# A change to a kernel

A Trainium2 kernel in raw Bass. Each change is traced through the code before it is run; then its result is given, and at the end why.

## The inputs

From the reference program:

~~~python
kernel_name = 'mk_recurrent_d1_jaxref_r4_ec451e'
_drawn_inputs = setup_inputs
def setup_inputs(seed: int=0):
    np.random.seed(seed)
    _w = jnp.asarray
    def _L0_attn_setup():
        import jax, jax.numpy as jnp
        import numpy as np
        B, S, D = (4, 512, 256)
        key = jax.random.key(seed)
        kx, kq, kk, kv = jax.random.split(key, 4)
        bound = float(np.sqrt(6.0 / (D + D)))
        return {'x': jax.random.normal(kx, (B, S, D), dtype=jnp.float32), 'WQ': jax.random.uniform(kq, (D, D), jnp.float32, -bound, bound), 'WK': jax.random.uniform(kk, (D, D), jnp.float32, -bound, bound), 'WV': jax.random.uniform(kv, (D, D), jnp.float32, -bound, bound)}
    _L0_attn_in = _L0_attn_setup()
    def _L0_ffn_setup():
        import jax, jax.numpy as jnp
        import numpy as np
        E = 8
        G = 4
        LG = 2
        TOPK = 2
        ROUTE_SCALE = 1.0
        def _grouped_mm(x, w, counts):
            counts = counts.astype(jnp.int32)
            if hasattr(jax.lax, 'ragged_dot'):
                return jax.lax.ragged_dot(x, w, counts)
            offs = jnp.cumsum(counts)
            eid = jnp.searchsorted(offs, jnp.arange(x.shape[0]), side='right')
            oh = jax.nn.one_hot(eid, w.shape[0], dtype=x.dtype)
            return jnp.einsum('nd,ne,edh->nh', x, oh, w)
        key = jax.random.key(seed)
        ks = jax.random.split(key, 8)
        bs, slen, dim, hid, shid = (2, 512, 256, 128, 256)
        std = 0.02
        return {'x': jax.random.normal(ks[0], (bs, slen, dim), jnp.float32), 'w_gate': jax.random.normal(ks[1], (E, dim), jnp.float32) * std, 'w1': jax.random.normal(ks[2], (E, dim, hid), jnp.float32) * std, 'w2': jax.random.normal(ks[3], (E, hid, dim), jnp.float32) * std, 'w3': jax.random.normal(ks[4], (E, dim, hid), jnp.float32) * std, 'sw1': jax.random.normal(ks[5], (shid, dim), jnp.float32) * std, 'sw2': jax.random.normal(ks[6], (dim, shid), jnp.float32) * std, 'sw3': jax.random.normal(ks[7], (shid, dim), jnp.float32) * std, 'expert_bias': jnp.zeros((E,), jnp.float32)}
    _L0_ffn_in = _L0_ffn_setup()
    _d = {'L0_attn_x': _L0_attn_in['x'], 'L0_attn_WQ': _L0_attn_in['WQ'], 'L0_attn_WK': _L0_attn_in['WK'], 'L0_attn_WV': _L0_attn_in['WV'], 'L0_ffn_w_gate': _L0_ffn_in['w_gate'], 'L0_ffn_w1': _L0_ffn_in['w1'], 'L0_ffn_w2': _L0_ffn_in['w2'], 'L0_ffn_w3': _L0_ffn_in['w3'], 'L0_ffn_sw1': _L0_ffn_in['sw1'], 'L0_ffn_sw2': _L0_ffn_in['sw2'], 'L0_ffn_sw3': _L0_ffn_in['sw3'], 'L0_ffn_expert_bias': _L0_ffn_in['expert_bias']}
    _x0 = _d['L0_attn_x']
    _d['L0_attn_x'] = jax.random.normal(jax.random.fold_in(jax.random.key(seed), 1), (8, 512, 256), dtype=_x0.dtype)
    del _x0
    return _d
def setup_inputs(seed=0):
    import zlib
    import numpy as np
    out = dict(_drawn_inputs(seed))
    spreads = {'L0_ffn_expert_bias': (0.0, 0.8)}
    factors = {'L0_attn_WQ': 8.0,
     'L0_attn_WK': 8.0,
     'L0_attn_WV': 8.0,
     'L0_ffn_w_gate': 8.0,
     'L0_ffn_w1': 8.0,
     'L0_ffn_w2': 8.0,
     'L0_ffn_w3': 8.0,
     'L0_ffn_sw1': 8.0,
     'L0_ffn_sw2': 8.0,
     'L0_ffn_sw3': 8.0}
    for name, (base, spread) in spreads.items():
        noise = np.random.default_rng([zlib.crc32(name.encode()), seed]).standard_normal(out[name].shape)
        drawn = base * np.exp(spread * noise) if base else spread * noise
        out[name] = jnp.asarray(drawn.astype(out[name].dtype))
    for name, factor in factors.items():
        out[name] = (out[name] * factor).astype(out[name].dtype)
    return out
~~~

## The kernel

This version passes the check below. Parts that the changes do not touch are left out, as marked.

~~~python
from contextlib import ExitStack
import concourse.bass as bass
import concourse.mybir as mybir
F32 = mybir.dt.float32
F32R = mybir.dt.float32r
BF16 = mybir.dt.bfloat16
ALU = mybir.AluOpType
ACT = mybir.ActivationFunctionType
AX = mybir.AxisListType
P = 128
EPS = 1e-5
MASKED = -3.0e38
DROPPED = 1.0e38
def build(nc, x, WQ, WK, WV, w_gate, w1, w2, w3, sw1, sw2, sw3, expert_bias, out):
    B, S, D = x.shape
    E, _, H = w1.shape
    T = S // P
    C = D // P
    NT = B * T
    NTOK = B * S
    VG = D + E
    K = 2
    NR = NT * K
    RB = NR // B
    RG = RB // 2
    PAIRS = E * E
    G = 4
    assert S == 512 and D == 256 and H == P and E == 8 and PAIRS == 64 and RG == 4
    with ExitStack() as ctx:
        def sb(name, shape, dt=F32):
            return ctx.enter_context(nc.sbuf_tensor(name, shape, dt))
        def sem(name):
            return ctx.enter_context(nc.semaphore(name))
        bank = [ctx.enter_context(nc.psum_tensor(f"bank{i}", [P, 512], F32)) for i in range(8)]
        xT_hi_all = sb("xT_hi_all", [P, B, C, S], F32R)
        xT_lo_all = sb("xT_lo_all", [P, B, C, S], F32R)
        attn_all = sb("attn_all", [P, NT, D])
        logits = sb("logits", [P, NT, E])
        ident = sb("ident", [P, P])
# ... lines 40 to 43 left out
        before = sb("before", [P, G, G])
# ... lines 45 to 58 left out
        w13 = sb("w13", [P, 2, E, C, H])
# ... lines 60 to 64 left out
        x_ring = sb("x_ring", [P, 2, T, D])
# ... lines 66 to 76 left out
        XT, VV, QT, PT = 2 * C * S, 2 * 2 * T * VG, 2 * C * S, 2 * 2 * S
        arena = sb("arena", [P, XT + VV + QT + PT], F32R)
        v_ring = arena[:, XT:XT + VV].rearrange("p (r h t d) -> p r h t d", r=2, h=2, t=T)
# ... lines 80 to 100 stand in the diff
        gate = w13_flat[:, 2 * C * S:3 * C * S].rearrange("p (t d) -> p t d", t=T)
        row_silu = w13_flat[:, 3 * C * S:4 * C * S].rearrange("p (g r d) -> p g r d", g=2, r=RG)
        w_rows = sb("w_rows", [P, NR])
# ... lines 104 to 109 stand in the diff
        l_sum = sb("l_sum", [P, NT])
        l_inv = sb("l_inv", [P, NT])
        raw_flat = raw_qkv[:, :, :, :].rearrange("p n c d -> p (n c d)")
        RT = NT * E
        ra, rb, rc, rs = [raw_flat[:, n * RT:(n + 1) * RT].rearrange("p (t e) -> p t e", e=E) for n in range(4)]
        scratch_end = [4 * RT]
        def scratch(n):
            scratch_end[0] += n
            return raw_flat[:, scratch_end[0] - n:scratch_end[0]]
        beats = scratch(T * G * 2 * G).rearrange("p (t g u h) -> p t g u h", t=T, g=G, u=2)
        rank = scratch(T * G).rearrange("p (t g) -> p t g", t=T)
        left = scratch(T * E).rearrange("p (t e) -> p t e", t=T)
        best = scratch(T * E).rearrange("p (t e) -> p t e", t=T)
# ... lines 123 to 128 stand in the diff
        at_or_past = raw_flat[:, 0:NR * (E - 1)].rearrange("p (r e) -> p r e", e=E - 1)
        g_of = raw_flat[:, 2 * RT:2 * RT + NR]
        sum_w, pair_out = raw_flat[:, 0:H], raw_flat[:, H:H + PAIRS]
        names = """x0_half0 x0_half1 w_loaded x_loaded out_stored0 out_stored1 last_stored experts_loaded
            const_part const_ready wq_turned wq_ready wk_ready m_summed m_hi_ready m_ready wvg_hi wvg_ready gate_turned
# ... lines 134 to 140 stand in the diff
            inv_part wqk_loaded sum_ready sum_turned pairs_ready last_tile_done last_gate_done last_gated x6_loaded x7_loaded added6 stored6 x0_hi x0_lo x0_turned gate_loaded x0_part x0_stats x0_var x0_rstd pairs_turned pairs_kept pairs_out spread0 spread1 last_summed bias_loaded""".split()
        s = {n: sem(n) for n in names}
        x_v = x.rearrange("b (t p) d -> b p t d", p=P)
        out_v = out.rearrange("b (t p) d -> b p t d", p=P)
        block = ctx.enter_context(nc.Block())
        LOOP1 = B - 2
# ... lines 147 to 152 stand in the diff
        def _(sp):
            def load_x(b, slot_b):
                sp.dma_start(x_ring[:, slot_b % 2, :, :], x_v[b, :, :, :]).then_inc(s["x_loaded"], 16)
            for half in range(2):
                t2 = slice(2 * half, 2 * half + 2)
                sp.dma_start(x_ring[:, 0, t2, :], x_v[0, :, t2, :]).then_inc(s[f"x0_half{half}"], 16)
            for n, w in enumerate((WQ, WK)):
                sp.dma_start(raw_qkv[:, n, :, :], w.rearrange("(c p) k -> p c k", p=P)).then_inc(s["wqk_loaded"], 16)
            sp.dma_start(raw_qkv[:, 2, :, :], WV.rearrange("(c p) k -> p c k", p=P)).then_inc(s["w_loaded"], 16)
            sp.dma_start(raw_gate[:, :], w_gate).then_inc(s["gate_loaded"], 16)
            sp.dma_start(bias_bc[:, :], expert_bias.unsqueeze(0).to_broadcast([P, E])).then_inc(s["bias_loaded"], 16)
            load_x(1, 1)
            def step(b):
                sp.wait_ge(s["xn_done"], b + 1)
                sp.wait_ge(s["x_loaded"], 16 * b + 16)
                load_x(b + 2, b)
            step(0)
            for n, w in enumerate((sw1, sw3, sw2)):
                sp.dma_start(raw_sw[:, n, :, :], w.rearrange("(c p) k -> p c k", p=P)).then_inc(s["experts_loaded"], 16)
# ... lines 172 to 179 stand in the diff
            def load_pairs(i):
                for g in range(2):
                    if i > 1:
                        sp.wait_ge(s["one_hot_done"], 2 * (i - 1) + g + 1)
                    rows = pairs_dram[i * RB + g * RG:i * RB + (g + 1) * RG, :].rearrange("r p -> (r p)")
                    sp.dma_start(spread[:, g, :], rows.unsqueeze(0).to_broadcast([P, RG * P])).then_inc(s[f"spread{g}"], 16)
            sp.wait_ge(s["pairs_kept"], 1)
            sp.dma_start(pairs_dram, pair_T[:, :]).then_inc(s["pairs_out"], 16)
            sp.wait_ge(s["pairs_out"], 16)
            load_pairs(1)
            load_pairs(2)
            sp.wait_ge(s["x_turned"], C * B)
            sp.dma_start(xn[:, :, :], x_v[sequence(B - 2), :, :, :]).then_inc(s["x6_loaded"], 16)
            sp.wait_ge(s["sw_turned"], 3)
            sp.dma_start(x_last, x_v[0, :, :, :]).then_inc(s["x7_loaded"], 16)
# ... lines 195 to 198 left out
            for half in range(2):
                t2 = slice(2 * half, 2 * half + 2)
                sp.wait_ge(s["added6"], half + 1)
                sp.dma_start(out_v[sequence(B - 2), :, t2, :], xn[:, t2, :]).then_inc(s["stored6"], 16)
            for t in range(T):
                sp.wait_ge(s["last_summed"], t + 1)
# ... lines 205 to 210 left out
        def _(pool):
# ... lines 212 to 261 left out
            def keep_logits(b):
                pool.wait_ge(s["v_lo"], T * (b + 1))
                nc.gpsimd.tensor_tensor(logits[:, bass.ds(b * T, T), :], v_ring[:, b % 2, 0, :, D:VG].bitcast(F32),
                                        v_ring[:, b % 2, 1, :, D:VG].bitcast(F32), ALU.add).then_inc(s["logits_kept"], 1)
            def shift_logits(b):
                tiles = bass.ds(b * T, T)
                pool.wait_ge(s["logits_max"], b + 1)
                nc.gpsimd.tensor_tensor(ra[:, tiles, :], logits[:, tiles, :], l_max[:, tiles].unsqueeze(2).to_broadcast([P, T, E]),
                                        ALU.subtract).then_inc(s["shifted"], 1)
            def score(b):
                tiles = bass.ds(b * T, T)
                pool.wait_ge(s["inv_sum"], b + 1)
                nc.gpsimd.tensor_tensor(rc[:, tiles, :], rb[:, tiles, :], l_inv[:, tiles].unsqueeze(2).to_broadcast([P, T, E]),
                                        ALU.mult).then_inc(s["scored"], 1)
                pool.wait_ge(s["scored"], 3 * b + 1)
                nc.gpsimd.tensor_tensor(rs[:, tiles, :], rc[:, tiles, :], bias_bc[:, :].unsqueeze(1).to_broadcast([P, T, E]),
                                        ALU.add).then_inc(s["scored"], 1)
                pool.wait_ge(s["scored"], 3 * b + 2)
                both = rs[:, tiles, :].rearrange("p t (g u) -> p t g u", u=2)
                nc.gpsimd.tensor_tensor(gs[:, tiles, :], both[:, :, :, 0], both[:, :, :, 1], ALU.add).then_inc(s["scored"], 1)
# ... lines 282 to 287 stand in the diff
                normalise(b + 2, 0)
# ... lines 289 to 296 stand in the diff
            def add_x(i):
                pool.wait_ge(s["gated"], 2 * (i + 1))
                pool.dma_start(x_ring[:, i % 2, :, :], x_v[sequence(i), :, :, :], accum_op=ALU.add).then_inc(s[f"summed{i % 2}"], 16)
# ... lines 300 to 302 left out
        def _(pe):
            def mm(dst, lhsT, rhs, start, stop, **kw):
                return nc.tensor.matmul(dst, lhsT, rhs, start=start, stop=stop, skip_group_check=True, **kw)
# ... lines 306 to 323 left out
            sc_bank, pt_bank, pv_bank, v_bank, x_bank = bank[0:2], bank[2:4], bank[4], bank[5], bank[6:8]
            first_v_banks = [bank[0], bank[1], bank[2], bank[3]]
            x0_bank = [[bank[6], bank[7]], [bank[4], bank[5]]]
            def turn_x0():
                for t in range(T):
                    if t < T - 1:
                        pe.wait_ge(s["xn0_tiles"], t + 1)
                    else:
                        pe.wait_ge(s["xn_done"], 1)
# ... lines 333 to 338 left out
            def turn_x(b, c):
                pe.wait_ge(s["xn_done"], b + 1)
                if b > 0:
                    pe.wait_ge(s["q_lo"], C * b)
                for t in range(T):
                    ins = nc.tensor.transpose(x_bank[c][:, t * P:(t + 1) * P], xn[:, t, c * P:(c + 1) * P], ident[:, :])
                ins.then_inc(s["x_turned"], 1)
# ... lines 346 to 351 stand in the diff
                        pe.wait_ge(s["x0_lo"], C)
                else:
                    pe.wait_ge(s["v_lo"], T * b + t)
# ... lines 355 to 363 left out
            def scores(b, i):
                if i == 0:
                    pe.wait_ge(s["q_lo"], C * (b + 1))
                if i >= 2 or b > 0:
                    pe.wait_ge(s["exp_done"], T * b + i - 1)
                else:
                    pe.wait_ge(s["v_lo"], i + 1)
                n = (i + 1) * P
                tok = slice(i * P, n)
                dst = sc_bank[i % 2][:, 0:n]
                split_products(dst, [(qT[:, 0, c, tok], qT[:, 1, c, tok], xT_hi_all[:, b, c, 0:n], xT_lo_all[:, b, c, 0:n])
                                     for c in range(C)]).then_inc(s["scores_done"], 1)
            def turn_probs(b, i):
                pe.wait_ge(s["exp_done"], T * b + i + 1)
                if i >= 2 or b > 0:
                    pe.wait_ge(s["pT_lo"], T * b + i - 1)
                else:
                    pe.wait_ge(s["v_lo"], 2 + i + 1)
                for j in range(i + 1):
                    ins = nc.tensor.transpose(pt_bank[i % 2][:, j * P:(j + 1) * P], probs[:, i % 2, j * P:(j + 1) * P], ident[:, :])
                ins.then_inc(s["p_turned"], 1)
            def weigh(b, i):
                pe.wait_ge(s["pT_lo"], T * b + i + 1)
                if i > 0 or b > 0:
                    pe.wait_ge(s["attn_kept"], T * b + i)
                split_products(pv_bank[:, 0:D], [(pT[:, i % 2, 0, j * P:(j + 1) * P], pT[:, i % 2, 1, j * P:(j + 1) * P],
                                                  v_ring[:, b % 2, 0, j, 0:D], v_ring[:, b % 2, 1, j, 0:D])
                                                 for j in range(i + 1)]).then_inc(s["pv_done"], 1)
# ... lines 392 to 406 left out
            values(0, 2)
            pe.wait_ge(s["m_ready"], 1)
# ... lines 409 to 414 stand in the diff
                turn_x(p, 0)
# ... lines 416 to 421 stand in the diff
                values(p, 0)
                weigh(b, 0)
                queries(p, 0)
                turn_probs(b, 2)
                values(p, 1)
                queries(p, 1)
                weigh(b, 1)
                values(p, 2)
                turn_probs(b, 3)
                weigh(b, 2)
                values(p, 3)
                weigh(b, 3)
            step(0)
            for b in range(1, LOOP1):
                step(b)
            step(B - 2)
            b = B - 1
            sw_bank = [x_bank[0], x_bank[1], v_bank]
            def turn_sw(n):
                if n == 0:
                    pe.wait_ge(s["experts_loaded"], 16 * 6)
                pe.wait_ge(*((s["q_lo"], C * B) if n < 2 else (s["v_lo"], T * B)))
                for kc in range(C):
                    for dc in range(C):
# ... lines 446 to 479 stand in the diff
                if i > 0:
                    pe.wait_ge(s["h_mult_done"], C * i + hc - (C - 1))
                hid = slice(hc * P, (hc + 1) * P)
                split_products(dst[hc][:, :], [(swT[:, 0, w, c, hid], swT[:, 1, w, c, hid], xT_hi_all[:, b, c, :], xT_lo_all[:, b, c, :])
                                               for c in range(C)]).then_inc(s[done], 1)
            def routed_out():
                mm(o_bank[:, 0:D], zero_bf[:, 0:P], zero_bf[:, :], True, False)
                pe.wait_ge(s["pairs_ready"], 1)
# ... lines 488 to 493 left out
            def shared_out(i, half):
                if half == 0:
                    pe.wait_ge(s["h_lo"], C * (i + 1))
# ... lines 497 to 501 left out
            def turn_pairs():
                mm(acc_bank[0:NR, 3 * P:4 * P], pair_rows[:, :], ident_bf[:, :], True, True).then_inc(s["pairs_turned"], 1)
            def spread_pairs(g):
                if g == 1:
                    pe.wait_ge(s["one_hot_done"], g)
                for j in range(RG):
                    r = g * RG + j
                    ins = mm(bc_bank[:, j * P:(j + 1) * P], pair_rows[:, r:r + 1].to_broadcast([P, P]), ident_bf[:, :], True, True)
                ins.then_inc(s["bc_done"], 1)
            def gather(i, g):
                pe.wait_ge(s["one_hot_done"], 2 * i + g + 1)
# ... lines 513 to 519 stand in the diff
                pe.wait_ge(s["pair_one_hot_done"], 2 * i + g + 1)
                for j in range(RG):
# ... lines 522 to 558 stand in the diff
                gather(i, 0)
                hidden(i, 1, 0, h1_bank, "h1_done")
                shared_out(i - 1, 1)
                gather(i, 1)
                hidden(i, 1, 1, h3_bank, "h3_done")
# ... lines 564 to 579 left out
            pe.wait_ge(s["sum_ready"], 1)
            nc.tensor.transpose(bc_bank[:, 0:PAIRS], sum_w[0:PAIRS, :], ident[0:PAIRS, 0:PAIRS]).then_inc(s["sum_turned"], 1)
# ... lines 582 to 588 left out
        def _(act):
            sc_bank, pt_bank, pv_bank, v_bank, x_bank = bank[0:2], bank[2:4], bank[4], bank[5], bank[6:8]
            first_v_banks = [bank[0], bank[1], bank[2], bank[3]]
            def copy(dst, src, scale=1.0):
                return nc.scalar.activation(dst, src, ACT.Copy, scale=scale)
# ... lines 594 to 619 left out
            def p_high(b, i):
# ... lines 621 to 624 left out
                copy(pT[:, i % 2, 0, 0:n], pt_bank[i % 2][:, 0:n]).then_inc(s["pT_hi"], 1)
            def keep_attn(b, i):
                act.wait_ge(s["pv_done"], T * b + i + 1)
                act.wait_ge(s["inv_done"], T * b + i + 1)
                copy(attn_all[:, b * T + i, :], pv_bank[:, 0:D], scale=row_inv[:, i:i + 1]).then_inc(s["attn_kept"], 1)
# ... lines 630 to 634 left out
            copy(WVG_hi[:, :, 0:D], raw_qkv[:, 2, :, :]).then_inc(s["wvg_hi"], 1)
# ... lines 636 to 638 left out
            copy(probs[:, 0, :], bank[0][:, :]).then_inc(s["wq_ready"], 1)
# ... lines 640 to 642 left out
            copy(WVG_hi[:, :, D:VG], bank[2][:, 0:C * E].rearrange("p (c e) -> p c e", c=C)).then_inc(s["wvg_hi"], 1)
            act.wait_ge(s["m_summed"], 1)
            copy(M_hi[:, :, :].rearrange("p c d -> p (c d)"), bank[3][:, :], scale=D ** -0.5).then_inc(s["m_hi_ready"], 1)
            v_high(0, 0)
            v_high(0, 1)
            v_high(0, 2)
# ... lines 649 to 654 stand in the diff
                x_high(p, 0)
                soft(b, 1)
# ... lines 657 to 662 stand in the diff
                keep_attn(b, 0)
                q_high(p, 0)
                v_high(p, 1)
                p_high(b, 2)
                soft(b, 3)
                q_high(p, 1)
# ... lines 669 to 676 stand in the diff
                step(b)
            step(B - 2)
            b = B - 1
            sw_bank = [x_bank[0], x_bank[1], v_bank]
            def sw_high(n):
                act.wait_ge(s["sw_turned"], n + 1)
                copy(swT[:, 0, n, :, :].rearrange("p c d -> p (c d)"), sw_bank[n][:, :]).then_inc(s["sw_hi"], 1)
            soft(b, 0)
            soft(b, 1)
            exp_logits(b)
            p_high(b, 0)
# ... lines 688 to 694 left out
            sw_high(2)
# ... lines 696 to 706 stand in the diff
                if i > 0:
                    act.wait_ge(s["h_mult_done"], C * i + hc - (C - 1))
                nc.scalar.activation(h_silu[:, hc, :], h1_bank[hc][:, :], ACT.Silu).then_inc(s["h_silu_done"], 1)
            def h_high(i, hc):
                act.wait_ge(s["h_mult_done"], C * i + hc + 1)
                if i > 0:
                    act.wait_ge(s["o_done"], 2 * i)
                copy(hT[:, 0, hc, :], h_full[:, hc, :]).then_inc(s["h_hi"], 1)
            def silu_rows(i, g):
                act.wait_ge(s["route"], ROUTED)
# ... lines 717 to 731 left out
            def silu_out(i, half):
                act.wait_ge(s["o_done"], 2 * i + half + 1)
                if isinstance(i, int) and i < 2:
                    act.wait_ge(s["xn_done"], B - 1 + i)
                else:
                    act.wait_ge(s[f"out_stored{i % 2}"], 16 * (i // 2))
                to = x_ring[:, i % 2, :, :]
# ... lines 739 to 752 stand in the diff
                silu_out(i - 1, 0)
                silu_rows(i, 0)
                rows_high(i, 0)
                silu_hidden(i, 1)
# ... lines 757 to 774 left out
            for t, src in enumerate((o_bank, acc_bank, g_bank, bc_bank)):
                act.wait_ge(s["last_tile_done"], t + 1)
                nc.scalar.activation(gate[:, t, :], src[:, 0:D], ACT.Silu).then_inc(s["last_gate_done"], 1)
        @block.vector
        def _(dve):
            sc_bank, pt_bank, pv_bank, v_bank, x_bank = bank[0:2], bank[2:4], bank[4], bank[5], bank[6:8]
            first_v_banks = [bank[0], bank[1], bank[2], bank[3]]
            def low(dst, src, high):
                return nc.vector.tensor_tensor(dst, src, high.bitcast(F32), ALU.subtract)
# ... lines 784 to 856 left out
            def route(b, k):
                dve.wait_ge(s["route"], 2 + ROUTE * b + k)
                tiles = bass.ds(b * T, T)
                sums, scores = gs[:, tiles, :], rs[:, tiles, :]
                expert = 0 if k < 12 else 1
                if k == 0:
                    dve.wait_ge(s["scored"], 3 * (b + 1))
                if k < 2:
                    ins = nc.vector.tensor_tensor(beats[:, :, :, k, :], sums.unsqueeze(2).to_broadcast([P, T, G, G]),
                                                  sums.unsqueeze(3).to_broadcast([P, T, G, G]), (ALU.is_gt, ALU.is_equal)[k])
                elif k == 2:
                    ins = nc.vector.tensor_tensor(beats[:, :, :, 1, :], beats[:, :, :, 1, :],
                                                  before[:, :, :].unsqueeze(1).to_broadcast([P, T, G, G]), ALU.mult)
                elif k == 3:
                    ins = nc.vector.tensor_reduce(rank, beats.rearrange("p t g u h -> p t g (u h)"), AX.X, ALU.add)
                elif k == 4:
                    ins = nc.vector.tensor_scalar(rank, rank, 2.0, -DROPPED, ALU.is_ge, ALU.mult)
                elif k == 5:
                    ins = nc.vector.tensor_tensor(left.rearrange("p t (g u) -> p t g u", u=2), scores.rearrange("p t (g u) -> p t g u", u=2),
                                                  rank.unsqueeze(3).to_broadcast([P, T, G, 2]), ALU.add)
                elif k in (6, 12):
                    ins = nc.vector.tensor_reduce(largest, left, AX.X, ALU.max)
                elif k in (7, 13):
                    ins = nc.vector.tensor_tensor(best, left, largest.unsqueeze(2).to_broadcast([P, T, E]), ALU.is_equal)
                elif k in (8, 14):
                    ins = nc.vector.scalar_tensor_tensor(out=best, in0=best, scalar=-8.0, in1=iota_e[:, :].unsqueeze(1).to_broadcast([P, T, E]),
                                                         op0=ALU.mult, op1=ALU.add)
                elif k in (9, 15):
                    ins = nc.vector.tensor_reduce(e_of[:, tiles, expert], best, AX.X, ALU.min)
                elif k in (10, 16):
                    ins = nc.vector.tensor_tensor(picked[:, :, expert, :], iota_em[:, :].unsqueeze(1).to_broadcast([P, T, E]),
                                                  e_of[:, tiles, expert:expert + 1].to_broadcast([P, T, E]), ALU.is_equal)
                elif k == 11:
                    ins = nc.vector.scalar_tensor_tensor(out=left, in0=picked[:, :, 0, :], scalar=-DROPPED, in1=left, op0=ALU.mult, op1=ALU.add)
                elif k == 17:
                    ins = nc.vector.tensor_tensor(w_picked, picked, rc[:, tiles, :].unsqueeze(2).to_broadcast([P, T, K, E]), ALU.mult)
                elif k == 18:
                    ins = nc.vector.tensor_reduce(w_rows[:, bass.ds(b * RB, RB)].rearrange("p (t k) -> p t k", k=K), w_picked, AX.X, ALU.add)
                elif k == 19:
                    ins = nc.vector.tensor_tensor(at_least[:, tiles, :, :], iota_em[:, :].unsqueeze(1).unsqueeze(1).to_broadcast([P, T, K, E]),
                                                  e_of[:, tiles, :].unsqueeze(3).to_broadcast([P, T, K, E]), ALU.is_ge)
                ins.then_inc(s["route"], 1)
# ... lines 899 to 923 left out
            nc.vector.tensor_tensor(pair_of_partition[:, :], partition[:, :], upper[:, :], ALU.add).then_inc(s["route"], 1)
# ... lines 925 to 945 left out
            def step(b, norm=True):
# ... lines 947 to 1010 left out
            def sw_low(n):
                dve.wait_ge(s["sw_hi"], n + 1)
                low(swT[:, 1, n, :, :].rearrange("p c d -> p (c d)"), sw_bank[n][:, :],
                    swT[:, 0, n, :, :].rearrange("p c d -> p (c d)")).then_inc(s["sw_ready"], 1)
            def also(*steps):
                for k in steps:
                    route(b - 1, k)
            row_max(b, 0)
            logits_max(b)
# ... lines 1020 to 1027 stand in the diff
            logits_sum(b)
            also(4)
# ... lines 1030 to 1048 left out
            also(16)
            invert(b, 3)
# ... lines 1051 to 1062 stand in the diff
            dve.wait_ge(s["route"], ROUTED + 1)
            nc.vector.tensor_tensor(at_or_past, row_id[:, :, :].rearrange("p t k -> p (t k)").unsqueeze(2).to_broadcast([P, NR, E - 1]),
                                    ends[:, 0:E - 1].unsqueeze(1).to_broadcast([P, NR, E - 1]), ALU.is_ge).then_inc(s["route"], 1)
            dve.wait_ge(s["route"], ROUTED + 2)
            nc.vector.tensor_reduce(g_of, at_or_past, AX.X, ALU.add).then_inc(s["route"], 1)
            dve.wait_ge(s["route"], ROUTED + 3)
# ... lines 1069 to 1075 stand in the diff
                elif g == 0:
                    dve.wait_ge(s["rows_ready"], 1)
                nc.vector.tensor_tensor(pair_one_hot[:, g, :, :], iota_pair[:, :].unsqueeze(1).to_broadcast([P, RG, PAIRS]),
                                        pair_rows[:, bass.ds(i * RB + g * RG, RG)].unsqueeze(2).to_broadcast([P, RG, PAIRS]),
                                        ALU.is_equal).then_inc(s["pair_one_hot_done"], 1)
            def one_hot(i, g):
                if i > 0:
                    dve.wait_ge(s[f"spread{g}"], 16 * i)
                    dve.wait_ge(s["gathered"], 2 * i + g - 1)
                else:
                    dve.wait_ge(s["bc_done"], g + 1)
# ... lines 1087 to 1098 stand in the diff
            def rows_low(i, g):
                dve.wait_ge(s["rows_hi"], 2 * i + g + 1)
                for j in range(RG):
                    ins = nc.vector.scalar_tensor_tensor(out=silu_split[:, g, j, 1, :], in0=row_silu[:, g, j, :],
                                                         scalar=w_rows[:, bass.ds(i * RB + g * RG + j, 1)],
                                                         in1=silu_split[:, g, j, 0, :].bitcast(F32),
                                                         op0=ALU.mult, op1=ALU.subtract)
                ins.then_inc(s["rows_lo"], 1)
            def gate_attn(i, half):
                dve.wait_ge(s["gate_done"], 2 * i + half + 1)
                b = sequence(i)
# ... lines 1110 to 1122 stand in the diff
            def step2(i):
                one_hot(i, 0)
# ... lines 1125 to 1147 left out
            h_mult(i, 1)
# ... lines 1149 to 1157 stand in the diff
            def add_x6(half):
                t2 = slice(2 * half, 2 * half + 2)
                dve.wait_ge(s["gated"], 2 * (i - 1) + half + 1)
                nc.vector.tensor_tensor(xn[:, t2, :], xn[:, t2, :], x_ring[:, (i - 1) % 2, t2, :], ALU.add).then_inc(s["added6"], 1)
# ... lines 1162 to 1165 left out
            for t in range(T):
                dve.wait_ge(s["last_gate_done"], t + 1)
                nc.vector.tensor_tensor(gate[:, t, :], gate[:, t, :], attn_all[:, t, :], ALU.mult).then_inc(s["last_gated"], 1)
                dve.wait_ge(s["last_gated"], t + 1)
                nc.vector.tensor_tensor(x_last[:, t, :], x_last[:, t, :], gate[:, t, :], ALU.add).then_inc(s["last_summed"], 1)
# ... lines 1171 to 1186 left out
~~~

## The check

Each version is built for the chip and then run in the instruction-level simulator with its race detector on. The run must end, and the outputs must be finite and agree with the reference within bounds. A version can fail by a data race, a semaphore race, a deadlock, NaN or inf, wrong values, a read of memory that it has not written, or a refusal by the build. The simulator fills memory that was never written with NaN and refuses most reads of bytes that still belong to an earlier tile.

## Change 1, to the kernel above

~~~diff
--- before.py
+++ after.py
@@ -80,21 +80,23 @@
         qT = arena[:, XT + VV:XT + VV + QT].rearrange("p (h c s) -> p h c s", h=2, c=C)
         pT = arena[:, XT + VV + QT:].rearrange("p (r h s) -> p r h s", r=2, h=2)
         SW, HT, SS, OH, PO = 2 * 3 * C * D, 2 * C * S, 2 * RG * 2 * H, RG * P, 2 * RG * PAIRS
-        assert SW + HT + SS + 2 * OH + PO + P <= XT + VV + QT + PT
+        assert SW + HT + SS + 2 * OH + PO <= XT + VV + QT + PT
         part_end = [0]
         def part(n):
             part_end[0] += n
             return arena[:, part_end[0] - n:part_end[0]]
         swT = part(SW).rearrange("p (h w c d) -> p h w c d", h=2, w=3, c=C)
-        A_stack = part(P)
         assert part_end[0] <= XT + VV // 2
         hT = part(HT).rearrange("p (h c s) -> p h c s", h=2, c=C)
         silu_split = part(SS).rearrange("p (g r h d) -> p g r h d", g=2, r=RG, h=2)
         one_hot_T = part(2 * OH).rearrange("p (g s) -> p g s", g=2)
         pair_one_hot = part(PO).rearrange("p (g r s) -> p g r s", g=2, r=RG)
-        A_T = sb("A_T", [P, P], F32R)
-        B_T = sb("B_T", [P, PAIRS])
-        xn8 = sb("xn8", [P, C, 8])
+        A_stack = sb("A_stack", [P, P], F32R)
+        B_rows = sb("B_rows", [PAIRS, H])
+        first8 = sb("first8", [P, C, 16], F32R)
+        w_split = arena[:, 0:XT].rearrange("p (r h d) -> p r h d", r=2, h=2)
+        A_halves, B_halves = x_ring[:, 0, 0, :].rearrange("p (h d) -> p h d", h=2), x_ring[0:PAIRS, 0, 1, :].rearrange("p (h d) -> p h d", h=2)
+        tables_dram = nc.dram_tensor("tables", [2, E, 8, 2, H], F32).ap()
         w13_flat = w13[:, :, :, :, :].rearrange("p a e c h -> p (a e c h)")
         h_silu = w13_flat[:, 0:C * S].rearrange("p (c s) -> p c s", c=C)
         h_full = w13_flat[:, C * S:2 * C * S].rearrange("p (c s) -> p c s", c=C)
@@ -104,6 +106,7 @@
         pair_rows = sb("pair_rows", [P, NR], BF16)
         pair_T = sb("pair_T", [NR, P], BF16)
         spread = sb("spread", [P, 2, RG * P], BF16)
+        table_cols = spread[0:16, :, :].rearrange("p g s -> p (g s)").bitcast(F32).rearrange("p (e d) -> p e d", e=4)
         pairs_dram = nc.dram_tensor("pairs", [NR, P], BF16).ap()
         gs = sb("gs", [P, NT, G])
         l_max = sb("l_max", [P, NT])
@@ -123,6 +126,8 @@
         picked = scratch(T * K * E).rearrange("p (t k e) -> p t k e", t=T, k=K)
         w_picked = scratch(T * K * E).rearrange("p (t k e) -> p t k e", t=T, k=K)
         largest = scratch(T)
+        A_sum = scratch(H)
+        assert scratch_end[0] <= 3 * C * D
         e_of = sb("e_of", [P, NT, K])
         at_least = sb("at_least", [P, NT, K, E], BF16)
         ends = sb("ends", [P, E])
@@ -134,7 +139,7 @@
             stats_part stats_done rstd_part rstd_done centered xn0_tiles xn_done x_turned x_hi x_lo
             v_summed v_hi v_lo logits_kept q_summed q_hi q_lo scores_done masked max_done exp_done
             p_turned pT_hi pT_lo pv_done inv_done attn_kept
-            sw_turned sw_hi sw_ready xn8_ready tables_summed b_kept a_split a_turned a_ready
+            sw_turned sw_hi sw_ready first8_part first8_ready table_hi table_lo tables_summed tables_kept tables_out tables_back a_summed a_hi a_ready b_ready sum_part
             route logits_max shifted route_exp inv_sum scored counted rows_ready
             h1_done h3_done h_silu_done h_mult_done h_hi h_lo o_done gate_done gated summed0 summed1
             bc_done one_hot_done gathered rows_silu rows_hi rows_lo pair_one_hot_done accumulated0 accumulated1
@@ -147,6 +152,10 @@
         WARM_UP = 30
         ROUTE = 20
         ROUTED = 2 + ROUTE * B
+        TABLES = 2
+        assert TABLES + 4 == LOOP1
+        def table_weights(k):
+            return w13[:, k // 4, 2 * (k % 4):2 * (k % 4) + 2, :, :].rearrange("p e c h -> p (e c h)")
         def sequence(i):
             return 0 if i == B - 1 else i + 1
         @block.sync
@@ -172,8 +181,21 @@
             for n, w in enumerate((w1, w3)):
                 sp.dma_start(w13[:, n, :, :, :], w.rearrange("e (c p) h -> p e c h", p=P)).then_inc(s["experts_loaded"], 16)
             sp.dma_start(w2_sb[:, :, :], w2.rearrange("e h d -> h e d")).then_inc(s["experts_loaded"], 16)
-            for b in range(1, LOOP1):
+            for b in range(1, TABLES + 1):
                 step(b)
+            for b in range(TABLES, LOOP1):
+                n, e4 = (b - TABLES) // 2, 4 * ((b - TABLES) % 2)
+                if b + 1 < LOOP1:
+                    step(b + 1)
+                sp.wait_ge(s["tables_kept"], b - TABLES + 1)
+                for h in range(2):
+                    sp.dma_start(tables_dram[n, e4:e4 + 4, :, h, :].rearrange("g j d -> j g d"),
+                                 table_cols[8 * h:8 * h + 8, :, :]).then_inc(s["tables_out"], 16)
+            sp.wait_ge(s["tables_out"], 16 * 8)
+            sp.wait_ge(s["xn_done"], B - 1)
+            for rows in (slice(0, PAIRS), slice(PAIRS, P)):
+                sp.dma_start(A_halves[rows, :, :], tables_dram[0, :, :, :, :].rearrange("g j h d -> (g j) h d")).then_inc(s["tables_back"], 16)
+            sp.dma_start(B_halves, tables_dram[1, :, :, :, :].rearrange("g j h d -> (g j) h d")).then_inc(s["tables_back"], 16)
             def store(i):
                 sp.wait_ge(s[f"summed{i % 2}"], 16 * (i // 2 + 1))
                 sp.dma_start(out_v[sequence(i), :, :, :], x_ring[:, i % 2, :, :]).then_inc(s[f"out_stored{i % 2}"], 16)
@@ -282,6 +304,13 @@
             rstd_of(1)
             keep_logits(0)
             pool.wait_ge(s["bias_loaded"], 16)
+            pool.wait_ge(s["x0_lo"], C)
+            nc.gpsimd.tensor_copy(first8[:, :, 0:8], xT_hi_all[:, 0, :, 0:8]).then_inc(s["first8_ready"], 1)
+            nc.gpsimd.tensor_copy(first8[:, :, 8:16], xT_lo_all[:, 0, :, 0:8]).then_inc(s["first8_ready"], 1)
+            def table_low(k):
+                pool.wait_ge(s["table_hi"], k + 1)
+                nc.gpsimd.tensor_tensor(w_split[:, k % 2, 1, :], table_weights(k), w_split[:, k % 2, 0, :].bitcast(F32),
+                                        ALU.subtract).then_inc(s["table_lo"], 1)
             for b in range(0, LOOP1):
                 shift_logits(b)
                 rstd_of(b + 2)
@@ -289,8 +318,21 @@
                 normalise(b + 2, 1)
                 score(b)
                 keep_logits(b + 1)
+                if TABLES <= b + 1 < TABLES + 4:
+                    table_low(2 * (b + 1 - TABLES))
+                    table_low(2 * (b + 1 - TABLES) + 1)
             shift_logits(B - 2)
             score(B - 2)
+            pool.wait_ge(s["tables_back"], 16 * 3)
+            pool.wait_ge(s["scored"], 3 * (B - 1))
+            nc.gpsimd.tensor_tensor(B_rows[:, :], B_halves[:, 0, :], B_halves[:, 1, :], ALU.add
+                                    ).then_inc(s["b_ready"], 1)
+            pool.wait_ge(s["b_ready"], 1)
+            nc.gpsimd.tensor_tensor(A_sum[:, :], A_halves[:, 0, :], A_halves[:, 1, :], ALU.add).then_inc(s["a_summed"], 1)
+            pool.wait_ge(s["a_hi"], 1)
+            nc.gpsimd.tensor_tensor(A_stack[PAIRS:P, :], A_sum[PAIRS:P, :], A_stack[PAIRS:P, :].bitcast(F32), ALU.subtract
+                                    ).then_inc(s["a_ready"], 1)
+            pool.wait_ge(s["a_ready"], 1)
             keep_logits(B - 1)
             shift_logits(B - 1)
             score(B - 1)
@@ -346,6 +388,8 @@
             def values(b, t):
                 tok = slice(t * P, (t + 1) * P)
                 dst = v_bank
+                if t == 0 and TABLES < b <= TABLES + 4:
+                    pe.wait_ge(s["tables_kept"], b - TABLES)
                 if b == 0:
                     dst = first_v_banks[t]
                     if t < 2:
@@ -409,6 +453,16 @@
             queries(0, 0)
             queries(0, 1)
             values(0, 3)
+            def tables(n):
+                pe.wait_ge(s["first8_ready"], 2)
+                pe.wait_ge(s["v_lo"], T * (n + TABLES + 1))
+                for u in range(2):
+                    pe.wait_ge(s["table_lo"], 2 * n + u + 1)
+                    w = w_split[:, u, :, :].rearrange("p h (e c d) -> p h e c d", e=2, c=C)
+                    for c in range(C):
+                        for h in range(2):
+                            ins = mm(v_bank[0:16, u * D:(u + 1) * D], first8[:, c, :], w[:, h, :, c, :], c == 0 and h == 0, c == C - 1 and h == 1)
+                ins.then_inc(s["tables_summed"], 1)
             def step(b):
                 p = b + 1
                 scores(b, 0)
@@ -416,6 +470,8 @@
                 scores(b, 1)
                 turn_x(p, 1)
                 turn_probs(b, 0)
+                if TABLES <= b < TABLES + 4:
+                    tables(b - TABLES)
                 scores(b, 2)
                 scores(b, 3)
                 turn_probs(b, 1)
@@ -446,34 +502,6 @@
                         ins = nc.tensor.transpose(sw_bank[n][:, kc * D + dc * P:kc * D + (dc + 1) * P],
                                                   raw_sw[:, n, dc, kc * P:(kc + 1) * P], ident[:, :])
                 ins.then_inc(s["sw_turned"], 1)
-            table_bank = [x_bank[0], x_bank[1]]
-            def table(n, quarter):
-                pe.wait_ge(s["xn8_ready"], 1)
-                pe.wait_ge(s["sw_ready"], 1 + n)
-                for g in range(quarter * E // 4, (quarter + 1) * E // 4):
-                    for c in range(C):
-                        ins = mm(table_bank[n][:, g * 8:(g + 1) * 8], w13[:, n, g, c, :], xn8[:, c, :],
-                                 c == 0, c == C - 1)
-                ins.then_inc(s["tables_summed"], 1)
-            scores(b, 0)
-            scores(b, 1)
-            turn_sw(0)
-            turn_probs(b, 0)
-            scores(b, 2)
-            turn_sw(1)
-            turn_probs(b, 1)
-            scores(b, 3)
-            turn_sw(2)
-            table(0, 0)
-            weigh(b, 0)
-            turn_probs(b, 2)
-            table(0, 1)
-            weigh(b, 1)
-            turn_probs(b, 3)
-            table(0, 2)
-            weigh(b, 2)
-            table(0, 3)
-            weigh(b, 3)
             h1_bank, h3_bank, o_bank, bc_bank, g_bank, acc_bank = bank[0:2], bank[2:4], bank[4], bank[5], bank[6], bank[7]
             def hidden(i, hc, w, dst, done):
                 b = sequence(i)
@@ -513,7 +541,7 @@
                 if g == 1 or i > 0:
                     pe.wait_ge(s["rows_silu"], RB * i + RG * g)
                 for j in range(RG):
-                    ins = mm(g_bank[:, j * H:(j + 1) * H], one_hot_T[:, g, j * P:(j + 1) * P], A_stack, True, True)
+                    ins = mm(g_bank[:, j * H:(j + 1) * H], one_hot_T[:, g, j * P:(j + 1) * P], A_stack[:, :], True, True)
                 ins.then_inc(s["gathered"], 1)
             def accumulate(i, g):
                 pe.wait_ge(s["rows_lo"], 2 * i + g + 1)
@@ -522,37 +550,47 @@
                     ins = mm(acc_bank[0:PAIRS, 0:2 * H], pair_one_hot[:, g, j, :],
                              silu_split[:, g, j, :, :].rearrange("p h d -> p (h d)"), False, True)
                 ins.then_inc(s[f"accumulated{g}"], 1)
-            pe.wait_ge(s["a_split"], 2)
-            nc.tensor.transpose(x_bank[0][:, 0:P], A_T[:, :].bitcast(F32), ident[:, :]).then_inc(s["a_turned"], 1)
-            table(1, 0)
+            scores(b, 0)
+            scores(b, 1)
+            turn_sw(0)
+            turn_probs(b, 0)
+            scores(b, 2)
+            turn_sw(1)
+            turn_probs(b, 1)
+            scores(b, 3)
+            turn_sw(2)
+            weigh(b, 0)
+            turn_probs(b, 2)
+            weigh(b, 1)
+            turn_probs(b, 3)
+            weigh(b, 2)
             pe.wait_ge(s["sw_ready"], 3)
             pe.wait_ge(s["exp_done"], T * B)
             hidden(0, 0, 0, h1_bank, "h1_done")
-            table(1, 1)
+            weigh(b, 3)
+            hidden(0, 1, 0, h1_bank, "h1_done")
+            pe.wait_ge(s["pT_lo"], T * B)
+            hidden(0, 0, 1, h3_bank, "h3_done")
+            hidden(0, 1, 1, h3_bank, "h3_done")
             pe.wait_ge(s["route"], ROUTED)
             for n in range(4):
                 ins = mm(bc_bank[:, 0:P], ones_bf[:, :], at_least[:, :, :, :].rearrange("p t k e -> p (t k e)")[:, n * P:(n + 1) * P],
                          n == 0, n == 3)
             ins.then_inc(s["counted"], 1)
-            pe.wait_ge(s["pT_lo"], T * B)
-            hidden(0, 0, 1, h3_bank, "h3_done")
-            table(1, 2)
+            hidden(1, 0, 0, h1_bank, "h1_done")
             pe.wait_ge(s["rows_ready"], 1)
             turn_pairs()
             spread_pairs(0)
-            hidden(0, 1, 0, h1_bank, "h1_done")
             pe.wait_ge(s["a_ready"], 1)
             gather(0, 0)
             spread_pairs(1)
+            gather(0, 1)
             pe.wait_ge(s["pairs_kept"], 1)
-            table(1, 3)
-            hidden(0, 1, 1, h3_bank, "h3_done")
-            gather(0, 1)
             pe.wait_ge(s["attn_kept"], T * B)
-            pe.wait_ge(s["b_kept"], 1)
             mm(acc_bank[0:PAIRS, 0:2 * H], zero_bf[:, 0:PAIRS], zero_bf[:, 0:2 * H], True, True)
             def step2(i):
-                hidden(i, 0, 0, h1_bank, "h1_done")
+                if i > 1:
+                    hidden(i, 0, 0, h1_bank, "h1_done")
                 hidden(i, 0, 1, h3_bank, "h3_done")
                 shared_out(i - 1, 0)
                 accumulate(i - 1, 0)
@@ -649,6 +687,17 @@
             q_high(0, 0)
             q_high(0, 1)
             v_high(0, 3)
+            def table_high(n, u):
+                if n == 0 and u == 0:
+                    act.wait_ge(s["experts_loaded"], 16 * 6)
+                if n > 0:
+                    act.wait_ge(s["tables_summed"], n)
+                copy(w_split[:, u, 0, :], table_weights(2 * n + u)).then_inc(s["table_hi"], 1)
+            def table_keep(n):
+                act.wait_ge(s["tables_summed"], n + 1)
+                if n > 0:
+                    act.wait_ge(s["tables_out"], 16 * 2 * n)
+                copy(table_cols.rearrange("p e d -> p (e d)"), v_bank[0:16, :]).then_inc(s["tables_kept"], 1)
             def step(b):
                 p = b + 1
                 soft(b, 0)
@@ -657,6 +706,8 @@
                 p_high(b, 0)
                 x_high(p, 1)
                 exp_logits(b)
+                if TABLES <= b < TABLES + 4:
+                    table_keep(b - TABLES)
                 v_high(p, 0)
                 p_high(b, 1)
                 soft(b, 2)
@@ -669,8 +720,15 @@
                 keep_attn(b, 1)
                 v_high(p, 2)
                 p_high(b, 3)
+                if b == B - 2:
+                    act.wait_ge(s["a_summed"], 1)
+                    copy(A_stack[:, :], A_sum[:, :]).then_inc(s["a_hi"], 1)
+                if TABLES <= b + 1 < TABLES + 4:
+                    table_high(b + 1 - TABLES, 0)
                 keep_attn(b, 2)
                 v_high(p, 3)
+                if TABLES <= b + 1 < TABLES + 4:
+                    table_high(b + 1 - TABLES, 1)
                 keep_attn(b, 3)
             step(0)
             for b in range(1, LOOP1):
@@ -696,11 +754,7 @@
             p_high(b, 3)
             keep_attn(b, 1)
             keep_attn(b, 2)
-            act.wait_ge(s["tables_summed"], 4)
-            copy(A_T[:, 0:PAIRS], x_bank[0][:, 0:PAIRS]).then_inc(s["a_split"], 1)
             keep_attn(b, 3)
-            act.wait_ge(s["a_turned"], 1)
-            copy(A_stack, x_bank[0][:, 0:P]).then_inc(s["a_ready"], 1)
             h1_bank, h3_bank, o_bank, bc_bank, g_bank, acc_bank = bank[0:2], bank[2:4], bank[4], bank[5], bank[6], bank[7]
             def silu_hidden(i, hc):
                 act.wait_ge(s["h1_done"], C * i + hc + 1)
@@ -739,14 +793,14 @@
                 nc.scalar.activation(to[:, 2 * half:2 * half + 2, :].rearrange("p t d -> p (t d)"), o_bank[:, :],
                                      ACT.Silu).then_inc(s["gate_done"], 1)
             silu_hidden(0, 0)
+            silu_hidden(0, 1)
+            h_high(0, 0)
             act.wait_ge(s["pairs_turned"], 1)
             copy(pair_T[:, :], acc_bank[0:NR, 3 * P:4 * P]).then_inc(s["pairs_kept"], 1)
-            h_high(0, 0)
             silu_rows(0, 0)
-            silu_hidden(0, 1)
             rows_high(0, 0)
+            h_high(0, 1)
             silu_rows(0, 1)
-            h_high(0, 1)
             rows_high(0, 1)
             def step2(i):
                 silu_hidden(i, 0)
@@ -1020,8 +1074,6 @@
             also(0)
             row_max(b, 1)
             also(1)
-            nc.vector.tensor_tensor(xn8[:, :, :], xT_hi_all[:, 0, :, 0:8].bitcast(F32), xT_lo_all[:, 0, :, 0:8].bitcast(F32),
-                                    ALU.add).then_inc(s["xn8_ready"], 1)
             also(2)
             invert(b, 0)
             also(3)
@@ -1051,12 +1103,16 @@
             also(17)
             p_low(b, 3)
             also(18, 19)
-            for k in range(5):
+            h1_bank, h3_bank, o_bank, bc_bank, g_bank, acc_bank = bank[0:2], bank[2:4], bank[4], bank[5], bank[6], bank[7]
+            def h_mult(i, hc):
+                dve.wait_ge(s["h_silu_done"], C * i + hc + 1)
+                dve.wait_ge(s["h3_done"], C * i + hc + 1)
+                if i > 0:
+                    dve.wait_ge(s["h_lo"], C * i + hc + 1 - C)
+                nc.vector.tensor_tensor(h_full[:, hc, :], h3_bank[hc][:, :], h_silu[:, hc, :], ALU.mult).then_inc(s["h_mult_done"], 1)
+            for k in range(ROUTE):
                 route(b, k)
-            dve.wait_ge(s["a_split"], 1)
-            low(A_T[:, PAIRS:P], x_bank[0][:, 0:PAIRS], A_T[:, 0:PAIRS]).then_inc(s["a_split"], 1)
-            for k in range(5, ROUTE):
-                route(b, k)
+            h_mult(0, 0)
             dve.wait_ge(s["counted"], 1)
             nc.vector.tensor_reduce(ends[:, :], bank[5][:, 0:P].rearrange("p (r e) -> p e r", e=E), AX.X, ALU.add
                                     ).then_inc(s["route"], 1)
@@ -1069,7 +1125,6 @@
             nc.vector.scalar_tensor_tensor(out=pair_rows[:, :], in0=g_of, scalar=float(E),
                                            in1=e_of[:, :, :].rearrange("p t k -> p (t k)"),
                                            op0=ALU.mult, op1=ALU.add).then_inc(s["rows_ready"], 1)
-            h1_bank, h3_bank, o_bank, bc_bank, g_bank, acc_bank = bank[0:2], bank[2:4], bank[4], bank[5], bank[6], bank[7]
             def pair_one_hots(i, g):
                 if i > 0:
                     dve.wait_ge(s[f"accumulated{g}"], i)
@@ -1087,12 +1142,6 @@
                 ids = bc_bank[:, :] if i == 0 else spread[:, g, :]
                 nc.vector.tensor_scalar(one_hot_T[:, g, :], ids, pair_of_partition[:, 0:1], None,
                                         ALU.is_equal).then_inc(s["one_hot_done"], 1)
-            def h_mult(i, hc):
-                dve.wait_ge(s["h_silu_done"], C * i + hc + 1)
-                dve.wait_ge(s["h3_done"], C * i + hc + 1)
-                if i > 0:
-                    dve.wait_ge(s["h_lo"], C * i + hc + 1 - C)
-                nc.vector.tensor_tensor(h_full[:, hc, :], h3_bank[hc][:, :], h_silu[:, hc, :], ALU.mult).then_inc(s["h_mult_done"], 1)
             def h_low(i, hc):
                 dve.wait_ge(s["h_hi"], C * i + hc + 1)
                 low(hT[:, 1, hc, :], h_full[:, hc, :], hT[:, 0, hc, :]).then_inc(s["h_lo"], 1)
@@ -1110,13 +1159,10 @@
                 g2 = x_ring[:, i % 2, 2 * half:2 * half + 2, :]
                 return nc.vector.tensor_tensor(g2, g2, attn_all[:, bass.ds(b * T + 2 * half, 2), :], ALU.mult)
             pair_one_hots(0, 0)
-            h_mult(0, 0)
             one_hot(0, 0)
+            h_mult(0, 1)
             one_hot(0, 1)
             h_low(0, 0)
-            dve.wait_ge(s["tables_summed"], 8)
-            nc.vector.tensor_copy(B_T[:, :], bank[7][:, 0:PAIRS]).then_inc(s["b_kept"], 1)
-            h_mult(0, 1)
             rows_low(0, 0)
             h_low(0, 1)
             pair_one_hots(0, 1)
@@ -1149,9 +1195,12 @@
             dve.wait_ge(s["accumulated0"], B)
             dve.wait_ge(s["accumulated1"], B)
             nc.vector.tensor_reduce(sum_w[0:PAIRS, :], acc_bank[0:PAIRS, 0:2 * H].rearrange("p (h d) -> p d h", h=2),
-                                    AX.X, ALU.add).then_inc(s["sum_ready"], 1)
+                                    AX.X, ALU.add).then_inc(s["sum_part"], 1)
+            dve.wait_ge(s["b_ready"], 1)
+            dve.wait_ge(s["sum_part"], 1)
+            nc.vector.tensor_tensor(sum_w[0:PAIRS, :], sum_w[0:PAIRS, :], B_rows[:, :], ALU.mult).then_inc(s["sum_ready"], 1)
             dve.wait_ge(s["sum_turned"], 1)
-            nc.vector.tensor_tensor(pair_out, bc_bank[:, 0:PAIRS], B_T[:, :], ALU.mult).then_inc(s["pairs_ready"], 1)
+            nc.vector.tensor_copy(pair_out, bc_bank[:, 0:PAIRS]).then_inc(s["pairs_ready"], 1)
             gate_attn(i - 1, 1).then_inc(s["gated"], 1)
             h_low(i, 0)
             h_low(i, 1)
~~~

### Trace

1. Hunks, in order.
- Arena: `A_stack` leaves the parts. New `A_stack`, `B_rows`, `first8`; `w_split` views `arena[:, 0:XT]`; `A_halves`/`B_halves` view `x_ring` slot 0; DRAM `tables`.
- `table_cols` views `spread`; `A_sum` joins the `raw_flat` scratch; semaphore names change; `TABLES = 2`.
- SP: table stores and reloads. Pool: `first8`, `table_low`, sums for B and A. PE: `tables(n)` in bank 5, old `table` gone, `hidden(0,...)` and `hidden(1,0,0)` moved up.
- ACT: `table_high`, `table_keep`, `A_stack` copy, reordered tail. DVE: `h_mult(0,0)` moved up; B multiplied before the transpose.

2. Sizes. XT=2048, VV=4·4·264=4224, QT=PT=2048, arena 10368. Parts: swT 0–3072, hT –5120, silu_split –7168, one_hot_T –8192, pair_one_hot –8704. Both asserts hold (3072 ≤ 4160). Scratch: 1024+128+16+32+32+64+64+4 = 1364, and `A_sum` ends at 1492 ≤ 1536. SBUF grows from 832 to 1152 bytes for the replaced tensors, so 320 bytes; the full total cannot be formed.

3. Does the 128-column shift of the parts meet live data? `h_low(0,0)` writes 4096–4608, over v_ring slot 1 (from 4160), read by `weigh(7,*)`. It follows `h_mult(0,0)`, whose `h3_done` ≥ 1 comes from `hidden(0,0,1)`, issued after `weigh(b,3)`; matmuls complete in program order. Pool's slot-1 read in `keep_logits(7)` precedes `score(7)`, which `route(7,0)` awaits before `h_mult(0,0)`. pair_one_hot at 8192–8704 touches qT and pT; it needs `rows_ready`, hence `counted`, issued after all scores and weighs.

4. `w_split`: [P,2,2,512] fills 2048 columns. No printed view of `arena` other than swT covers 0–2048. `table_high(n,u)` for n>0 waits `tables_summed` ≥ n, and `table_low(k)` waits `table_hi` ≥ k+1. `tables(n)` waits `table_lo` ≥ 2n+u+1. For n=1, u=0: ACT rewrites the hi half after `tables_summed`=1, which already implied `table_lo`=2. swT is written only after ACT passed `tables_summed` ≥ 4. That closes reuse.

5. Bank 5 during `tables(n)`, at b=n+2. The wait `v_lo` ≥ 4(n+3)=4(b+1) covers all values of batch b. ACT copies out in `table_keep`, and PE's `values(p,0)` waits `tables_kept` ≥ p−2, for p=3..6 the values 1..4. The second u's start clears the written bits but not data, as the Trainium skill's PSUM page says of `first_mm`; group u=0 is finished and its columns are never accumulated again. Output is 16 × 256 twice, one bank.

6. Are values laid out right? k=2n+u gives `w13[:, k // 4, 2*(k%4)...]`: n=0,1 are w1 experts 0–3, 4–7; n=2,3 w3. SP uses `(b-2)//2` and `4*((b-2)%2)`, which agree. Rows 0:8 hold x hi and 8:16 x lo, each times w hi plus w lo. Row g·8+j matches the old column `g*8`+j. `A_sum` carries A in both halves; `A_stack` is hi above and `A_sum` − hi below, as the transpose produced. B times summed rows before the transpose equals the old product after it.

7. `first8` source: tokens 0–7 lie in half 0. Pool waits `x0_lo` ≥ C, the same count that `values(0,t<2)` uses for those tokens. PE waits `first8_ready` ≥ 2.

8. SP and `table_cols`. 16×1024 bf16 is 16×512 fp32, matching `[16, 4, 128]`. After `tables_kept` ≥ n+1 two DMAs add 32 in total; `table_keep(n)` waits 32n, when exactly 32n can have been issued. No later increment can fill that count, so the DMA page's warning about shared semaphores does not bite. The final 128 equals 4·32, awaited before the DRAM reload and before `load_pairs` writes `spread`. SBUF partitions are stepped by dim 0 only.

9. `x_ring` slot 0. Its last batch is x6, loaded by `step(4)`; `xn_done` ≥ 7 means batch 6 is normalised. Next writer is `silu_out(0)`, whose own wait for the slot is `xn_done` ≥ 7. Is it ordered after Pool's reads? It needs `o_done` ≥ 1; PE issues `shared_out` after `a_ready` ≥ 1, and Pool signals that after both halves were added. Ordered.

10. Cycles. Pool sits after `score(6)` waiting for `tables_back` 48, then `a_hi`. ACT at b=6 waits `a_summed` after `p_high(6,3)`. Pool needs `inv_sum` 7, following ACT's earlier `exp_logits(6)`. The position of DVE's `logits_sum` inside `step` is left out; in the printed last block it stands early. SP's `step(5)` needs `xn_done` 6, reached in Pool's iteration 3, before `tables_kept` 3 is sought. Pool's `table_low(2n+1)` waits for ACT's copy after `v_high(b,3)`, which `keep_logits(b+1)` already needed through `v_lo`. No printed cycle.

11. Tail. `hidden(0,0,0)` writes bank 0 after `exp_done` 32, and `sw_ready` 3 covers swT. The h3 banks follow `pT_lo` 32. `hidden(1,0,0)` waits `h_mult_done` ≥ 2+0−1=1; DVE does `h_mult(0,0)` before `counted`, so PE cannot hang. `h1_done` then counts 1,2,3 in the order ACT expects, and `if i > 1` avoids a repeat. h_silu lies in w13, whose readers ended by `tables_summed` 4.

12. Removed waits. `b_kept` guarded bank 7's table; nothing now puts one there. The zeroing matmul follows `pairs_kept`, after ACT read `pair_T`; earlier x_bank data ended by `sw_ready` 3. `a_turned`/`a_split` guarded bank 6, now first used by `gather(0,0)` after the same `sw_ready`. `gather(0,1)` awaits `rows_silu` 4: ACT reaches `silu_rows(0,0)` through `h_high(0,0)` and `pairs_turned`, both earlier.

13. DVE tail: `h_mult(0,1)` needs `h_silu_done` 2 and `h3_done` 2, neither dependent on later DVE work. `one_hot(0,1)` needs `spread_pairs(1)`, which waits `one_hot_done` 1. `sum_part` orders the in-place product on `sum_w`, and `b_ready` orders B.

14. Operand rules. Pool touches SBUF only; the subtraction on partitions 64–127 keeps all operands there. The moving operand `w[:, h, :, c, :]` is [P,2,128] against a flat 256-column output; the counts match, though the skill does not say whether the builder wants equal ranks. Small residual doubt.

15. Weighing: no fault found. The riskiest new access is table data in `x_ring` slot 0, closed by `sp.wait_ge(s["xn_done"], B - 1)` and by `pe.wait_ge(s["a_ready"], 1)`. Residual risk lies in unseen DVE order and the matmul's operand shape. Forecast: it should pass.

Verdict before the run: it passes the check (chance of passing: 81 in 100).

### Result

The version passed the check.

## Why change 1 passed

A near version failed with a data race:

~~~text
PsumBankConflict: PSUM bank conflict (core 0): Activation READ(bank4) and the earlier PE WRITE(bank4) both use PSUM bank 4, partitions 0-31, and nothing orders them: the earlier instruction is PE instruction #385 and engine Activation is only synchronized with PE instructions through #375.
Prior Instruction I-881 :  PE Matmult out=[dt.float32@bank4_set+256:[[512, 16], [1, 256]]] in=[dt.float32r@arena_set+640:[[10368, 128], [256, 2], [1, 128]], dt.float32r@first8_set+16:[[32, 128], [1, 16]]] start_tensor_calc=False stop_tensor_calc=True tile_size=(128, 32) tile_position=(0, 0)  update:S[tables_summed]++1
[cut]
~~~

From that version to this one (the hunks that bear on the fault; 5 others are left out):

~~~diff
--- before.py
+++ after.py
@@ -385,4 +389,6 @@
                 tok = slice(t * P, (t + 1) * P)
                 dst = v_bank
+                if t == 0 and TABLES < b <= TABLES + 4:
+                    pe.wait_ge(s["tables_kept"], b - TABLES)
                 if b == 0:
                     dst = first_v_banks[t]
@@ -448,16 +454,15 @@
             queries(0, 1)
             values(0, 3)
-            def table(k):
-                if k == 0:
-                    pe.wait_ge(s["first8_ready"], 2)
-                pe.wait_ge(s["table_lo"], k + 1)
-                if k > 0:
-                    pe.wait_ge(s["tables_kept"], k)
-                w = w_split[:, k % 2, :, :].rearrange("p h (e c d) -> p h e c d", e=2, c=C)
-                for c in range(C):
-                    for h in range(2):
-                        ins = mm(pv_bank[0:16, D:2 * D], first8[:, c, :], w[:, h, :, c, :], c == 0 and h == 0, c == C - 1 and h == 1)
+            def tables(n):
+                pe.wait_ge(s["first8_ready"], 2)
+                pe.wait_ge(s["v_lo"], T * (n + TABLES + 1))
+                for u in range(2):
+                    pe.wait_ge(s["table_lo"], 2 * n + u + 1)
+                    w = w_split[:, u, :, :].rearrange("p h (e c d) -> p h e c d", e=2, c=C)
+                    for c in range(C):
+                        for h in range(2):
+                            ins = mm(v_bank[0:16, u * D:(u + 1) * D], first8[:, c, :], w[:, h, :, c, :], c == 0 and h == 0, c == C - 1 and h == 1)
                 ins.then_inc(s["tables_summed"], 1)
-            def step(b, tables=False):
+            def step(b):
                 p = b + 1
                 scores(b, 0)
@@ -466,4 +471,6 @@
                 turn_x(p, 1)
                 turn_probs(b, 0)
+                if TABLES <= b < TABLES + 4:
+                    tables(b - TABLES)
                 scores(b, 2)
                 scores(b, 3)
@@ -477,15 +484,11 @@
                 weigh(b, 1)
                 values(p, 2)
-                if tables:
-                    table(2 * (b - TABLES))
                 turn_probs(b, 3)
                 weigh(b, 2)
                 values(p, 3)
-                if tables:
-                    table(2 * (b - TABLES) + 1)
                 weigh(b, 3)
             step(0)
             for b in range(1, LOOP1):
-                step(b, tables=b >= TABLES)
+                step(b)
             step(B - 2)
             b = B - 1
@@ -685,23 +688,18 @@
             q_high(0, 1)
             v_high(0, 3)
-            def table_high(k):
-                if k == 0:
+            def table_high(n, u):
+                if n == 0 and u == 0:
                     act.wait_ge(s["experts_loaded"], 16 * 6)
-                if k >= 2:
-                    act.wait_ge(s["tables_summed"], k - 1)
-                copy(w_split[:, k % 2, 0, :], table_weights(k)).then_inc(s["table_hi"], 1)
-            def table_keep(k):
-                act.wait_ge(s["tables_summed"], k + 1)
-                if k >= 2:
-                    act.wait_ge(s["tables_out"], 16 * 2 * (k // 2))
-                e2 = 2 * (k % 2)
-                copy(table_cols[:, e2:e2 + 2, :].rearrange("p e d -> p (e d)"), pv_bank[0:16, D:2 * D]).then_inc(s["tables_kept"], 1)
-            def step(b, tables=False):
+                if n > 0:
+                    act.wait_ge(s["tables_summed"], n)
+                copy(w_split[:, u, 0, :], table_weights(2 * n + u)).then_inc(s["table_hi"], 1)
+            def table_keep(n):
+                act.wait_ge(s["tables_summed"], n + 1)
+                if n > 0:
+                    act.wait_ge(s["tables_out"], 16 * 2 * n)
+                copy(table_cols.rearrange("p e d -> p (e d)"), v_bank[0:16, :]).then_inc(s["tables_kept"], 1)
+            def step(b):
                 p = b + 1
-                if tables:
-                    table_high(2 * (b - TABLES))
                 soft(b, 0)
-                if tables:
-                    table_high(2 * (b - TABLES) + 1)
                 x_high(p, 0)
                 soft(b, 1)
@@ -709,4 +707,6 @@
                 x_high(p, 1)
                 exp_logits(b)
+                if TABLES <= b < TABLES + 4:
+                    table_keep(b - TABLES)
                 v_high(p, 0)
                 p_high(b, 1)
@@ -720,15 +720,18 @@
                 keep_attn(b, 1)
                 v_high(p, 2)
-                if tables:
-                    table_keep(2 * (b - TABLES))
                 p_high(b, 3)
+                if b == B - 2:
+                    act.wait_ge(s["a_summed"], 1)
+                    copy(A_stack[:, :], A_sum[:, :]).then_inc(s["a_hi"], 1)
+                if TABLES <= b + 1 < TABLES + 4:
+                    table_high(b + 1 - TABLES, 0)
                 keep_attn(b, 2)
                 v_high(p, 3)
-                if tables:
-                    table_keep(2 * (b - TABLES) + 1)
+                if TABLES <= b + 1 < TABLES + 4:
+                    table_high(b + 1 - TABLES, 1)
                 keep_attn(b, 3)
             step(0)
             for b in range(1, LOOP1):
-                step(b, tables=b >= TABLES)
+                step(b)
             step(B - 2)
             b = B - 1
~~~

The place most easily broken is the PSUM bank in which PE sums the tables while ACT drains other results. The near version wrote `pv_bank[0:16, D:2 * D]`, the unused half of bank 4. The message's `bank4_set+256` matmul, with arena offset 640 (u = 0, h = 1, c = 1), is the last one of an even `table(k)`. PE issued it after `weigh(b, 1)` and `values(p, 2)`. The clashing ACT read is likely `keep_attn(b, 1)`, which waits on PE only for that weigh's `pv_done` (its other wait is `inv_done`). ACT was synchronized through PE #375, the write was #385, and nothing made PE wait for that copy. Disjoint columns do not help: the PSUM page states the rule per bank and 32-partition quadrant, and the message applies it to bank 4, partitions 0-31.

This version uses bank 5 and orders both ends. `pe.wait_ge(s["v_lo"], T * (n + TABLES + 1))` lets PE write only once all four value tiles of batch b = n + 2 have been split: 12 for n = 0, 24 for n = 3. ACT's next read there, `table_keep(n)`, waits for `tables_summed` n + 1. `pe.wait_ge(s["tables_kept"], b - TABLES)` then holds `values(p, 0)` for p = 3 to 6 at counts 1 to 4. Between those waits, only the tables use bank 5.

On a chip. No chip run of this version is shown, and a pass in the simulator leaves that open.

The trace in hindsight. The forecast was right. Step 5 decided it: it counted both waits that enclose the tables' stay in bank 5, though it never considered the bank 4 placement that raced. Step 15 put the main risk in `x_ring` slot 0 instead; its ordering there holds. Step 12 is false in "after ACT read `pair_T`": ACT reads `acc_bank[0:NR, 3 * P:4 * P]` and writes `pair_T`, and the ordering drawn from it stands. Step 10 is off by one where it names `v_high(b, 3)`: in ACT's `step(b)` the second `table_high` follows `v_high(p, 3)` with p = b + 1, which is the tile that `keep_logits(b + 1)` needs, so its conclusion stands. The pass settles the doubt of step 14 about the [P,2,128] moving operand against 256 flat columns, and for this run the doubt of step 10 about the unprinted place of `logits_sum`. Step 5 took `v_lo` as covering both engines' bank 5 reads, although the bodies of the value splits are left out.

To carry over. When a side computation borrows PSUM, list every engine's accesses to that bank and quadrant, other columns included. Then find one wait before the first borrowed write and one before the bank's next ordinary write.
